# A change to a kernel

A Trainium2 kernel in raw Bass. Each change is traced through the code before it is run; then its result is given, and at the end why.

## The inputs

From the reference program:

~~~python
kernel_name = 'mk_hybrid_d1_jaxref_r8_f259c6'
~~~

The reference program's inputs, by name, type and shape:

~~~text
L0_attn_a_x: float32 [16, 256, 128]
L0_attn_a_head_dim_mask: int32 [128]
L0_attn_a_w_q: float32 [128, 128]
L0_attn_a_w_k: float32 [128, 128]
L0_attn_a_w_v: float32 [128, 128]
L0_attn_a_w_o: float32 [128, 128]
L0_attn_b_attn_W: float32 [128, 384]
L0_attn_b_attn_b: float32 [384]
L0_attn_b_out_W: float32 [128, 128]
L0_attn_b_out_b: float32 [128]
L0_ffn_router_w: float32 [128, 8]
L0_ffn_w1: float32 [8, 128, 512]
L0_ffn_b1: float32 [8, 512]
L0_ffn_w2: float32 [8, 512, 128]
L0_ffn_b2: float32 [8, 128]
L0_ffn_sw1: float32 [128, 512]
L0_ffn_sb1: float32 [512]
L0_ffn_sw2: float32 [512, 128]
L0_ffn_sb2: float32 [128]
~~~

## The kernel

This version passes the check below. Parts that the changes do not touch are left out, as marked.

~~~python
import math
from contextlib import ExitStack
import concourse.bass as bass
from concourse import mybir
ALU = mybir.AluOpType
ACT = mybir.ActivationFunctionType
AX = mybir.AxisListType
F32 = mybir.dt.float32
BF16 = mybir.dt.bfloat16
F32R = mybir.dt.float32r
I32 = mybir.dt.int32
U32 = mybir.dt.uint32
P = 128
SEQS, SEQ, D = 16, 256, 128
T = SEQS * SEQ
NT = T // P
PAIRS = SEQS // 2
# ... lines 18 to 20 left out
CH = 2
# ... lines 22 to 34 left out
MASKED = -1e30
SHARED_SCALE = 0.1
# ... lines 37 to 42 stand in the diff
DISPATCHED = 7
def need(eng, sem, value):
    if value > 0:
        eng.wait_ge(sem, value)
# ... lines 47 to 54 left out
def valid(pair):
    return 0 <= pair < PAIRS
def shifted_group(i, h, g, by):
    q = GRP * h + g + by
    return i + q // (2 * GRP), q // GRP % 2, q % GRP
class Signals:
    pass
def build(nc, x_in, hd_mask, w_q, w_k, w_v, w_o, attn_W, attn_b, out_W, out_b, router_w,
          w1, b1, w2, b2, sw1, sb1, sw2, sb2, out):
    with ExitStack() as ctx:
        def sb(name, shape, dt=F32):
            return ctx.enter_context(nc.sbuf_tensor(name, shape, dt))
        def sem(name):
            return ctx.enter_context(nc.semaphore(name))
# ... lines 69 to 75 stand in the diff
        rev = sb("rev", [P, E])
        neg_half = sb("neg_half", [P, 4])
# ... lines 78 to 104 left out
        row_add = sb("row_add", [P, SLOT_TILES])
        zs = sb("zs", [P, NT]); gx = sb("gx", [P, NT, E]); es = sb("es", [P, NT]); den = sb("den", [P, NT])
# ... lines 107 to 118 stand in the diff
            pT = shared_place.enter_context(nc.sbuf_tensor("pT", [P, 2, SEQ], F32))
            gT = shared_place.enter_context(nc.sbuf_tensor("gT", [P, SEQ], F32))
        qks = sb("qks", [P, 2, 2, 2, SEQ], F32R)
        oT = sb("oT", [P, GRP, SEQ])
        on = sb("on", [P, 2, HEADS, HD]); onT = sb("onT", [P, SEQ]); osum = sb("osum", [P, 2, HEADS])
# ... lines 124 to 126 left out
        hT = sb("hT", [P, 2, FT, CH * P])
        w1_s = [sb(f"w1_s{k}", [P, F]) for k in range(2)]
# ... lines 129 to 136 stand in the diff
        S = Signals()
        S.const_pool = sem("const_pool")
        S.const_dve = sem("const_dve")
        S.x_head = sem("x_head")
        S.x_second = sem("x_second")
        S.x_tail = sem("x_tail")
        S.w_in = sem("w_in")
        S.w_moe_in = sem("w_moe_in")
        S.bias_in = sem("bias_in")
        S.bias_tr = sem("bias_tr")
        S.bias_set = sem("bias_set")
        S.w_tr = sem("w_tr")
        S.w_trs = sem("w_trs")
        S.wfold_mm = sem("wfold_mm")
        S.wfold = sem("wfold")
# ... lines 152 to 159 stand in the diff
        S.ln_rstd = sem("ln_rstd")
        S.xn_ready = sem("xn_ready")
        S.xn_tr = sem("xn_tr")
        S.xnT_ready = sem("xnT_ready")
        S.gv_done = sem("gv_done")
        S.gT_ready = sem("gT_ready")
        S.v_ready = sem("v_ready")
        S.scores_done = sem("scores_done")
        S.max_ready = sem("max_ready")
        S.probs_ready = sem("probs_ready")
        S.probs_tr = sem("probs_tr")
        S.pT_ready = sem("pT_ready")
        S.y_done = sem("y_done")
        S.rsum_ready = sem("rsum_ready")
        S.attn_added = sem("attn_added")
        S.ln2_stats = sem("ln2_stats")
        S.ln2_mv = sem("ln2_mv")
        S.ln2_ve = sem("ln2_ve")
        S.ln2_rstd = sem("ln2_rstd")
        S.xn2_ready = sem("xn2_ready")
        S.xn2_tr = sem("xn2_tr")
        S.xn2T_ready = sem("xn2T_ready")
        S.logits_done = sem("logits_done")
        S.lead = sem("lead")
        S.exped = sem("exped")
        S.second = sem("second")
        S.counts_done = sem("counts_done")
        S.placed = sem("placed")
        S.limits = sem("limits")
        S.gated = sem("gated")
        S.slots1 = sem("slots1")
        S.slots2_even = sem("slots2_even")
        S.slots2_odd = sem("slots2_odd")
        S.xg_tr = sem("xg_tr")
        S.row_set = sem("row_set")
        S.xT_hi = sem("xT_hi")
        S.xT_ready = sem("xT_ready")
        S.w1_hi = sem("w1_hi")
        S.sw1_split = sem("sw1_split")
        S.w1_split = sem("w1_split")
        S.bias_added = sem("bias_added")
        S.h_done = sem("h_done")
        S.h_ready = sem("h_ready")
        S.yo_done = sem("yo_done")
        S.yo_ready = sem("yo_ready")
        S.w1_in0 = sem("w1_in0")
        S.w1_in1 = sem("w1_in1")
        S.y_in0 = sem("y_in0")
        S.y_in1 = sem("y_in1")
        S.comb = sem("comb")
        S.y_used = sem("y_used")
        S.tail_scaled = sem("tail_scaled")
        S.tail_half_dve = sem("tail_half_dve")
        S.tail_dve = sem("tail_dve")
        S.stored = sem("stored")
        S.wb_in = sem("wb_in")
        S.init_b = sem("init_b")
        S.tb_done = sem("tb_done")
        S.tb_ready = sem("tb_ready")
        S.qk_done = sem("qk_done")
        S.qk32_ready = sem("qk32_ready")
        S.vb_done = sem("vb_done")
# ... lines 222 to 233 stand in the diff
        S.neg_set = sem("neg_set")
        S.c_done = sem("c_done")
        S.exp_done = sem("exp_done")
        S.aff_done = sem("aff_done")
        S.pv_done = sem("pv_done")
        S.ot_ready = sem("ot_ready")
        S.otr_done = sem("otr_done")
        S.osum_ready = sem("osum_ready")
        S.on_ready = sem("on_ready")
        S.onT_done = sem("onT_done")
        S.onT_ready = sem("onT_ready")
        S.pr_done = sem("pr_done")
        S.xb_added = sem("xb_added")
        S.ob_added = sem("ob_added")
        S.v_set = sem("v_set")
# ... lines 249 to 258 stand in the diff
        def quad_pieces(l, q):
            return max(item_of_piece(l, 2 * q), item_of_piece(l, 2 * q + 1)) + 1
        def yb(w, l):
            if w < 4:
                return bank[(4, 6)[w % 2]]
            return bank[7 - w % 2]
# ... lines 265 to 267 left out
        def _(sp):
# ... lines 269 to 278 left out
            sp.dma_start(b2_b[:, :, :], b2.unsqueeze(0).broadcast_to([P, E, D])).then_inc(S.w_moe_in, 16)
            sp.dma_start(sb2_b[:, :], sb2.unsqueeze(0).broadcast_to([P, D])).then_inc(S.w_moe_in, 16)
            sp.dma_start(qkv_w[:, :, :, :].rearrange("p h c d -> p (h c d)"), attn_W).then_inc(S.wb_in, 16)
            sp.dma_start(ow[:, :], out_W).then_inc(S.wb_in, 16)
            sp.dma_start(ob_b[:, :], out_b.unsqueeze(0).broadcast_to([P, D])).then_inc(S.wb_in, 16)
# ... lines 284 to 294 left out
            def load(l, c):
# ... lines 296 to 298 left out
                rows = x_slots[CH * P * c:CH * P * (c + 1), :].rearrange("(p j) d -> p (j d)", j=CH)
                sp.dma_start(xg[:, g % RING, :, :].rearrange("p j d -> p (j d)"), rows).then_inc(gat[g % RING], 16)
# ... lines 301 to 315 left out
            def y_load(p, c):
# ... lines 317 to 358 stand in the diff
            weights(E + 1)
            rows_back(0)
            for p in range(2):
                for c in range(2):
                    y_load(p, c)
# ... lines 364 to 367 left out
            for q in range(PAIRS):
                for c in range(2):
                    rows = y_rows[c * T + 512 * q:c * T + 512 * (q + 1), :].rearrange("(t p) d -> p t d", p=P)
                    sp.dma_start(y_all[:, c, 4 * q:4 * q + 4, :], rows).then_inc(y_back[q], 16)
# ... lines 372 to 376 left out
        def _(pool):
            n_const = 0
            def const(ins):
                nonlocal n_const
                n_const += 1
                return ins.then_inc(S.const_pool, 1)
# ... lines 383 to 387 left out
            pool.wait_ge(S.const_pool, 5)
            const(pool.affine_select(out=ident[:, :], in_=ident[:, :], compare_op=ALU.not_equal, fill=1.0,
                                     base=0, pattern=[[-1, P]], channel_multiplier=1))
            const(pool.affine_select(out=before[:, :], in_=before[:, :], compare_op=ALU.is_gt, fill=0.0,
                                     base=0, pattern=[[1, P]], channel_multiplier=-1))
            const(pool.memset(ones_bf[:, :], 1.0))
            const(pool.iota(rev[:, :], [[-1, E]], base=E, channel_multiplier=0, allow_small_or_imprecise_dtypes=True))
            const(pool.memset(base_row[0:2, 0:E], 1.0))
            pool.wait_ge(S.const_pool, 10)
            const(pool.iota(base_row[0:1, 0:E], [[-CAP, E]], base=-CAP, channel_multiplier=0, allow_small_or_imprecise_dtypes=True))
            const(pool.iota(base_row[0:1, E:2 * E], [[CAP, E]], base=0, channel_multiplier=0, allow_small_or_imprecise_dtypes=True))
            const(pool.iota(first_slot[:, :], [[CAP, E]], base=0, channel_multiplier=0, allow_small_or_imprecise_dtypes=True))
            const(pool.iota(end_slot[:, :], [[CAP, E]], base=CAP, channel_multiplier=0, allow_small_or_imprecise_dtypes=True))
# ... lines 401 to 407 stand in the diff
            def rstd_of(q, n):
# ... lines 409 to 433 left out
            def scatter(l, c):
                g = NCH * l + c
                pool.wait_ge(S.yo_ready, item_of_chunk(l, c) + 1)
# ... lines 437 to 443 stand in the diff
                    pool.indirect_dma_start(y_rows, bass.IndirectOffsetOnAxis(ap=row_cur[:, g % ROWS, j:j + 1], axis=0),
# ... lines 445 to 463 left out
            def attn_b_consts():
                pool.wait_ge(S.wb_in, 16 * 4)
# ... lines 466 to 484 stand in the diff
                pool.tensor_tensor(xs, xs, ob_b[:, :].unsqueeze(1).broadcast_to([P, 4, D]), ALU.add).then_inc(S.ob_added, 1)
            def attn_b_pair(i):
                for h in range(2):
                    for g in range(GRP):
                        if h == 1 and g == 2 and valid(i + 2):
                            rstd_of(i + 2, PAIRS + i + 3)
                        t, par, gg = shifted_group(i, h, g, -2)
# ... lines 492 to 520 left out
        def _(pe):
# ... lines 522 to 524 left out
            pe.wait_ge(S.const_pool, N_CONST_POOL)
# ... lines 526 to 532 left out
            pe.matmul(bank[2][:, P:2 * P], wT[:, 2, :], wo_m[:, :], start=True, stop=True).then_inc(S.wfold_mm, 1)
# ... lines 534 to 590 left out
            def counts(n, bk):
                q = n % PAIRS
                pe.wait_ge(S.second, SECOND * (n + 1))
# ... lines 594 to 636 left out
            for i in range(-2, PAIRS):
                attn_a_pair(i)
                if i == -1:
                    pe.wait_ge(S.bias_in, 16 * 5)
                    pe.transpose(R_[:, 0:38], bias_rows[:, :], ident[0:38, 0:38]).then_inc(S.bias_tr, 1)
# ... lines 642 to 656 left out
            def first_mm(l, w):
# ... lines 658 to 669 left out
                if w < 2 and l == 0:
                    if w == 0:
                        pe.wait_ge(S.gT_ready, SEQS)
                        pe.wait_ge(S.v_ready, SEQS)
                    else:
# ... lines 675 to 681 stand in the diff
                        m = pe.matmul(bk[:, (f % 2) * 256:(f % 2) * 256 + 256], wt[:, wp, f * P:(f + 1) * P],
                                      xT_hl[:, w % 2, xp, :], start=(p == 0), stop=(p == 2))
                m.then_inc(S.h_done, 1)
            def second_mm(l, w):
# ... lines 686 to 693 left out
                if w == 0:
                    pe.wait_ge((S.probs_ready, S.ot_ready)[l], (SEQS, 2 * SEQS)[l])
                elif w == 1:
                    pe.wait_ge((S.attn_added, S.xb_added)[l], SEQS)
                elif w == 4:
                    pe.wait_ge(S.lead, LEAD * (PAIRS * (l + 1) - 1) + 2)
# ... lines 700 to 704 left out
            def moe(l, start, upto):
                last = PAIRS * (l + 1) - 1
                for w in range(start, upto):
# ... lines 708 to 715 left out
                    if w == start:
                        if l == 0:
                            pe.wait_ge(S.pT_ready, SEQS)
                            counts(last - 1, bank[5])
                        else:
                            pe.wait_ge(S.on_ready, SEQS)
                        r_transpose(last)
                    elif w == start + 2:
# ... lines 724 to 776 stand in the diff
                    need(pe, S.ot_ready, 2 * n + g // 2)
# ... lines 778 to 787 stand in the diff
            def b_transpose(t, par):
# ... lines 789 to 822 left out
            def out_project(t, par):
                n = 2 * t + par
                pe.wait_ge(S.onT_ready, n + 1)
                need(pe, S.qk32_ready, min(n + 5, SEQS))
                for qt in range(2):
                    m = pe.matmul(XB[:, qt * P:(qt + 1) * P], onT[:, qt * P:(qt + 1) * P], ow[:, :], start=True, stop=True)
                m.then_inc(S.pr_done, 1)
# ... lines 830 to 853 stand in the diff
                            if valid(i + 1):
# ... lines 855 to 857 left out
                        if g == 2:
                            if valid(i - 1):
                                out_project(i - 1, h)
# ... lines 861 to 863 left out
                                r_transpose(PAIRS + i - 2)
# ... lines 865 to 871 stand in the diff
                            pe.wait_ge(S.vb_ready, 1)
# ... lines 873 to 876 left out
                        t, par, gg = shifted_group(i, h, g, -GRP)
                        if g == 3 and valid(t):
                            if valid(i - 2):
                                if h == 0:
                                    pe.wait_ge(S.xn2T_ready, PAIRS + i - 1)
# ... lines 882 to 903 stand in the diff
                pe.wait_ge(S.lead, LEAD * (n - 1) + 2)
# ... lines 905 to 908 left out
                out_project(t, 1)
# ... lines 910 to 921 left out
        def _(act):
            for dst, src in ((wq, w_q), (wk, w_k), (wv, w_v), (wo, w_o)):
                act.dma_start(dst[:, :], src).then_inc(S.w_in, 16)
# ... lines 925 to 932 left out
            act.activation(wT[:, :, :].rearrange("p a d -> p (a d)"), bank[1][:, 0:3 * P], ACT.Copy).then_inc(S.w_trs, 1)
            RT_, GV_, SC_, PT_, R_ = bank[0], bank[1], bank[3:5], bank[5], bank[7]
            def xnT_copy(n):
# ... lines 936 to 938 left out
                act.activation(xnT[:, n % 2, :], RT_[:, 0:SEQ], ACT.Copy).then_inc(S.xnT_ready, 1)
            def v_copy(n):
                need(act, S.y_done, n - 1)
                act.activation(v_s[:, n % 2, :, :].rearrange("p a d -> p (a d)"), GV_[:, SEQ:2 * SEQ], ACT.Copy).then_inc(S.v_ready, 1)
# ... lines 943 to 950 left out
            def g_copy(n):
                act.wait_ge(S.gv_done, n + 1)
                need(act, S.scores_done, n)
                act.activation(gT[:, :], GV_[:, 0:SEQ], ACT.Copy).then_inc(S.gT_ready, 1)
            def p_copy(n):
                act.wait_ge(S.probs_tr, n + 1)
                need(act, S.y_done, n)
                act.activation(pT[:, :, :].rearrange("p a k -> p (a k)"), PT_[:, :], ACT.Copy).then_inc(S.pT_ready, 1)
            def r_copy(n):
                act.wait_ge(S.xn2_tr, n + 1)
                t = 4 * (n % PAIRS)
                act.activation(xnT_all[:, t * P:(t + 4) * P], R_[:, :], ACT.Copy).then_inc(S.xn2T_ready, 1)
            def gate_exps(n):
                q = n % PAIRS
                act.wait_ge(S.lead, LEAD * n + 2)
                act.activation(G[:, 4 * q:4 * q + 4, :], S_[:, :, :], ACT.Exp).then_inc(S.exped, 1)
# ... lines 967 to 992 left out
            for i in range(-2, PAIRS):
                attn_a_pair(i)
                if i == -1:
                    act.wait_ge(S.bias_tr, 1)
                    act.activation(bias_T[:, :], R_[:, 0:38], ACT.Copy).then_inc(S.bias_set, 1)
# ... lines 998 to 1019 left out
            def scale_tail(q):
                act.wait_ge(y_back[q], 32)
                act.wait_ge(S.gated, GATES * LAYERS)
# ... lines 1023 to 1029 stand in the diff
                need(act, S.otr_done, n)
                act.activation(oT[:, 2 * half:2 * half + 2, :].rearrange("p g t -> p (g t)"), OB[:, :], ACT.Copy).then_inc(S.ot_ready, 1)
            def on_copy(t, par):
# ... lines 1033 to 1035 left out
                act.activation(onT[:, :], XB[:, 0:SEQ], ACT.Copy).then_inc(S.onT_ready, 1)
            def bt_copy(t, par):
# ... lines 1038 to 1040 left out
                act.activation(xnT[:, par, :], ZB[:, 0:SEQ], ACT.Copy).then_inc(S.tb_ready, 1)
            def qk_bias(t, par):
# ... lines 1043 to 1045 left out
                act.activation(qk32[:, 0, :], XB[:, 0:SEQ], ACT.Identity, bias=bq_s[:, 0:1], scale=HD ** -0.5)
                act.activation(qk32[:, 1, :], XB[:, SEQ:2 * SEQ], ACT.Identity, bias=bias_T[:, 37:38]).then_inc(S.qk32_ready, 1)
# ... lines 1048 to 1060 stand in the diff
                need(act, S.pv_done, GRP * (n - 1))
                act.activation(v_ext[:, par, :, :, 0:HD], v_s[:, par, :, :].rearrange("p k (h d) -> p k h d", d=HD), ACT.Copy
                               ).then_inc(S.v_set, 1)
            def attn_b_pair(i):
                for h in range(2):
                    for g in range(GRP):
                        t, par, gg = shifted_group(i, h, g, -GRP)
# ... lines 1068 to 1075 left out
                            qk_bias(i + 1, h)
                        if i == -1 and h == 0 and g == 2:
# ... lines 1078 to 1086 stand in the diff
                        if g == 3 and h == 1 and valid(i - 2):
                            gate_exps(PAIRS + i - 2)
                        t, par, gg = shifted_group(i, h, g, GRP)
                        if g == 3 and valid(t):
# ... lines 1091 to 1097 stand in the diff
                exps_b(t, 1, 3)
                r_copy(n - 1)
# ... lines 1100 to 1112 left out
        def _(dve):
# ... lines 1114 to 1157 left out
            def lead(n, k):
                q, done = n % PAIRS, LEAD * n + k
                if k == 0:
                    dve.wait_ge(S.logits_done, n + 1)
                    dve.tensor_reduce(r1[:, :], logits, AX.X, ALU.max).then_inc(S.lead, 1)
                    return
                dve.wait_ge(S.lead, done)
                if k == 1:
                    need(dve, S.exped, n)
                    dve.tensor_tensor(S_[:, :, :], logits, over_e(r1[:, :]), ALU.subtract).then_inc(S.lead, 1)
                elif k == 2:
                    dve.scalar_tensor_tensor(out=t1[:, :, :], in0=S_[:, :, :], scalar=0.0, in1=rev_b, op0=ALU.is_ge, op1=ALU.mult
                                             ).then_inc(S.lead, 1)
                elif k == 3:
                    dve.tensor_reduce(r2[:, :], t1[:, :, :], AX.X, ALU.max).then_inc(S.lead, 1)
                else:
                    dve.tensor_tensor(MK[:, 4 * q:4 * q + 4, E:2 * E], t1[:, :, :], over_e(r2[:, :]), ALU.is_equal).then_inc(S.lead, 1)
            def second(n, k):
                q, done = n % PAIRS, SECOND * n + k
                mk = MK[:, 4 * q:4 * q + 4, :]
                if k == 0:
                    dve.wait_ge(S.exped, n + 1)
                    dve.wait_ge(S.lead, LEAD * (n + 1))
                    dve.scalar_tensor_tensor(out=t2[:, :, :], in0=mk[:, :, E:2 * E], scalar=0.5, in1=G[:, 4 * q:4 * q + 4, :],
                                             op0=ALU.is_lt, op1=ALU.mult).then_inc(S.second, 1)
                    return
                dve.wait_ge(S.second, done)
                if k == 1:
                    dve.tensor_reduce(r3[:, :], t2[:, :, :], AX.X, ALU.max).then_inc(S.second, 1)
                elif k == 2:
                    dve.tensor_tensor(t3[:, :, :], t2[:, :, :], over_e(r3[:, :]), ALU.is_equal).then_inc(S.second, 1)
                elif k == 3:
                    dve.tensor_tensor(t3[:, :, :], t3[:, :, :], rev_b, ALU.mult).then_inc(S.second, 1)
                elif k == 4:
                    dve.tensor_reduce(r4[:, :], t3[:, :, :], AX.X, ALU.max).then_inc(S.second, 1)
                elif k == 5:
                    dve.tensor_tensor(mk[:, :, 0:E], t3[:, :, :], over_e(r4[:, :]), ALU.is_equal).then_inc(S.second, 1)
                elif k == 6:
                    dve.tensor_reduce(cnt[:, :], mk.rearrange("p t e -> p e t"), AX.X, ALU.add).then_inc(S.second, 1)
                else:
                    need(dve, S.counts_done, n)
                    new, old = acc[:, n % 2, :], acc[:, (n + 1) % 2, :]
                    if q == 0:
                        dve.tensor_copy(new, cnt[:, :]).then_inc(S.second, 1)
                    else:
                        dve.tensor_tensor(new, old, cnt[:, :], ALU.add).then_inc(S.second, 1)
# ... lines 1204 to 1287 left out
            def maxes(n):
                par = n % 2
                dve.wait_ge(S.scores_done, n + 1)
                dve.tensor_reduce(negmax[:, par, :], SC_[par][:, :].rearrange("p (q k) -> p q k", q=2), AX.X, ALU.max,
                                  negate=True).then_inc(S.max_ready, 1)
# ... lines 1293 to 1371 left out
            for i in range(-2, PAIRS):
                if i == -1:
# ... lines 1374 to 1381 left out
                    dve.tensor_copy(m_vo[:, :], bank[2][:, P:2 * P]).then_inc(S.wfold, 1)
# ... lines 1383 to 1405 left out
            def y_copy(l, w):
                n, p = ITEMS * l + w, piece_of(l, w)
                rows = yb(w, l)[:, 0:CH * P].rearrange("p (a d) -> p a d", a=CH)
# ... lines 1409 to 1484 left out
            def combine(q, c):
# ... lines 1486 to 1490 left out
                for j in range(4):
                    t = 4 * q + j
# ... lines 1493 to 1512 stand in the diff
                                  ALU.subtract).then_inc(S.hilo_done, 1)
            def v_bias(t, par):
# ... lines 1515 to 1517 left out
                dve.tensor_tensor(v_s[:, par, :, :], ZB[:, 0:SEQ].rearrange("p (k d) -> p k d", k=2),
# ... lines 1519 to 1533 left out
            def add_out(t, par):
# ... lines 1535 to 1538 left out
                dve.tensor_tensor(xs, xs, XB[:, 0:SEQ].rearrange("p (k d) -> p k d", k=2), ALU.add).then_inc(S.xb_added, 1)
# ... lines 1540 to 1546 left out
            def attn_b_pair(i):
                for h in range(2):
# ... lines 1549 to 1556 stand in the diff
                            placed(PAIRS + i - 3, 1, MB)
# ... lines 1558 to 1561 left out
                        if g == 3 and valid(i - 1):
# ... lines 1563 to 1578 stand in the diff
                            placed(PAIRS + i - 3, 3, MB)
                            placed(PAIRS + i - 3, 4, MB)
                        if first:
                            lead(PAIRS + i - 2, 2)
# ... lines 1583 to 1610 left out
            def attn_b_end():
# ... lines 1612 to 1632 left out
                dve.wait_ge(S.xb_added, SEQS)
# ... lines 1634 to 1669 left out
~~~

## The check

Each version is built for the chip and then run in the instruction-level simulator with its race detector on. The run must end, and the outputs must be finite and agree with the reference within bounds. A version can fail by a data race, a semaphore race, a deadlock, NaN or inf, wrong values, a read of memory that it has not written, or a refusal by the build. The simulator fills memory that was never written with NaN and refuses most reads of bytes that still belong to an earlier tile.

## Change 1, to the kernel above

~~~diff
--- before.py
+++ after.py
@@ -37,6 +37,9 @@
 HEADS, HD = 16, 8
 GRP = HEADS // 4
 LAYERS = 2
+PARTS = 3
+QK_LOADS = 2 * PARTS * GRP
+UNITS = GRP * SEQS
 LEAD, SECOND, PLACED = 5, 8, 5
 LIMITS, GATES = 7, 14
 START = 3
@@ -69,7 +72,8 @@
         x_slots = nc.dram_tensor("x_slots", [E * CAP, XR], F32).ap()
         y_rows = nc.dram_tensor("y_rows", [2 * T, D], F32).ap()
         qk_rows = nc.dram_tensor("qk_rows", [2, P, 2, 2, SEQ], F32).ap()
-        bank = [ctx.enter_context(nc.psum_tensor(f"bank{k}", [P, 512], F32)) for k in range(8)]
+        front_banks = ctx.enter_context(nc.psum_tensor("front_banks", [P, 4, 512], F32))
+        bank = [front_banks[:, k, :] for k in range(4)] + [ctx.enter_context(nc.psum_tensor(f"bank{k}", [P, 512], F32)) for k in range(4, 8)]
         ident = sb("ident", [P, P])
         before = sb("before", [P, P], BF16)
         ones_bf = sb("ones_bf", [P, P], BF16)
@@ -107,12 +111,12 @@
         gk = sb("gk", [P, 2, NT]); gate = sb("gate", [P, 2, NT])
         with ExitStack() as shared_place:
             y_all = shared_place.enter_context(nc.sbuf_tensor("y_all", [P, 2, NT, D], F32))
-        bdk = sb("bdk", [P, 2, GRP, 4, SEQ], F32R)
+        kh = sb("kh", [P, 3, GRP, SEQ], F32R); qh = sb("qh", [P, 3, GRP, SEQ], F32R)
+        v_ext = sb("v_ext", [P, 2, 2, HEADS, 32])
         with ExitStack() as shared_place:
             xg = shared_place.enter_context(nc.sbuf_tensor("xg", [P, RING, CH, XR], F32))
             yo = shared_place.enter_context(nc.sbuf_tensor("yo", [P, RING, CH, D], F32))
-        pt = sb("pt", [P, 2, 3, 512])
-        qc = sb("qc", [P, 2, GRP, SEQ], F32R)
+        pt = sb("pt", [P, 2, 2, 3, 2, P])
         qk32 = sb("qk32", [P, 2, SEQ])
         with ExitStack() as shared_place:
             probs = shared_place.enter_context(nc.sbuf_tensor("probs", [P, 2, 2, SEQ], F32))
@@ -129,8 +133,7 @@
         w2_s = [sb(f"w2_s{k}", [P, FT, D]) for k in range(2)]
         row_cur = sb("row_cur", [P, ROWS, CH], U32)
         yab = sb("yab", [P, 2, 4, D])
-        v_ext = sb("v_ext", [P, 2, 2, HEADS, 32])
-        negp = sb("negp", [P, 2, 2, P])
+        negp = sb("negp", [P, 2, P]); negs = sb("negs", [P, 2, P], F32R)
         cmask = sb("cmask", [P, P], F32R); ident_r = sb("ident_r", [P, P], F32R)
         qkv_w = sb("qkv_w", [P, HEADS, 3, HD]); w3 = sb("w3", [P, 3, HEADS, HD]); ow = sb("ow", [P, D])
         bv_b = sb("bv_b", [P, HEADS, HD]); ob_b = sb("ob_b", [P, D]); bq_s = sb("bq_s", [P, 1])
@@ -152,8 +155,6 @@
         S.zero_set = sem("zero_set")
         S.slots_zeroed = sem("slots_zeroed")
         S.rows_zeroed = sem("rows_zeroed")
-        S.bdk_zeroed = sem("bdk_zeroed")
-        S.bdk_ones = sem("bdk_ones")
         S.ln_stats = sem("ln_stats")
         S.ln_mv = sem("ln_mv")
         S.ln_ve = sem("ln_ve")
@@ -222,12 +223,6 @@
         S.vb_ready = sem("vb_ready")
         S.hilo_hi = sem("hilo_hi")
         S.hilo_done = sem("hilo_done")
-        S.qks_stored0 = sem("qks_stored0")
-        S.qks_stored1 = sem("qks_stored1")
-        S.bdk_in0 = sem("bdk_in0")
-        S.bdk_in1 = sem("bdk_in1")
-        S.qc_in0 = sem("qc_in0")
-        S.qc_in1 = sem("qc_in1")
         S.a_done = sem("a_done")
         S.amax_done = sem("amax_done")
         S.negT_done = sem("negT_done")
@@ -249,10 +244,13 @@
         gat = [sem(f"loaded{k}") for k in range(RING)]
         sca = [sem(f"scattered{k}") for k in range(RING)]
         y_back = [sem(f"y_back{k}") for k in range(PAIRS)]
+        qks_stored = [sem(f"qks_stored{k}") for k in range(2)]
+        qk_in = [sem(f"qk_in{k}") for k in range(3)]
+        neg_in = [sem(f"neg_in{k}") for k in range(4)]
         slots2 = (S.slots2_even, S.slots2_odd)
         x_rows = x_in.rearrange("b (h p) d -> p (b h) d", p=P)
         out_rows = out.rearrange("b (h p) d -> p (b h) d", p=P)
-        N_CONST_POOL = 19
+        N_CONST_POOL = 18
         block = ctx.enter_context(nc.Block())
         TAIL_SCALE = {52: (0, 1), 53: (2, 3), 54: (4, 5), 55: (6, 7)}
         TAIL_STEP = {53: (0, 1), 54: (2, 3), 55: (4, 5)}
@@ -317,42 +315,40 @@
                 need(sp, (S.comb, S.y_used)[c], p)
                 rows = y_rows[c * T + 512 * p:c * T + 512 * (p + 1), :].rearrange("(t q) d -> q t d", q=P)
                 sp.dma_start(yab[:, c, :, :], rows).then_inc(y_in[c], 16)
-            def restack(t, par):
+            def split_heads(t, par):
                 n = 2 * t + par
-                rows_stored, k_in, q_in = ((S.qks_stored0, S.bdk_in0, S.qc_in0), (S.qks_stored1, S.bdk_in1, S.qc_in1))[par]
                 sp.wait_ge(S.hilo_done, n + 1)
-                need(sp, k_in, 16 * 12 * t)
-                need(sp, q_in, 48 * t)
-                sp.dma_start(qk_rows[par], qks[:, par, :, :, :].bitcast(F32)).then_inc(rows_stored, 16)
-                sp.wait_ge(rows_stored, 16 * t + 16)
-                need(sp, S.c_done, 3 * GRP * (n - 1))
+                need(sp, qk_in[(n - 2) % 3], 16 * QK_LOADS * ((n - 2) // 3 + 1))
+                sp.dma_start(qk_rows[par], qks[:, par, :, :, :].bitcast(F32)).then_inc(qks_stored[par], 16)
+                sp.wait_ge(qks_stored[par], 16 * t + 16)
+                need(sp, S.c_done, 2 * GRP * (n - 2))
                 rows = qk_rows[par].rearrange("(g r) a b t -> r g a b t", g=GRP)
-                for part, half in enumerate((0, 1, 0)):
-                    for j in range(4):
-                        r = HD * j
-                        sp.dma_start(bdk[32 * part + r:32 * part + r + HD, par, :, j, :].bitcast(F32), rows[r:r + HD, :, half, 1, :]
-                                     ).then_inc(k_in, 16)
-                for part, half in enumerate((0, 0, 1)):
-                    sp.dma_start(qc[32 * part:32 * part + 32, par, :, :].bitcast(F32), rows[:, :, half, 0, :]).then_inc(q_in, 16)
+                for dst, which, halves in ((kh, 1, (0, 1, 0)), (qh, 0, (0, 0, 1))):
+                    for part, half in enumerate(halves):
+                        for j in range(4):
+                            r = 32 * j + HD * part
+                            sp.dma_start(dst[r:r + HD, n % 3, :, :].bitcast(F32), rows[HD * j:HD * j + HD, :, half, which, :]
+                                         ).then_inc(qk_in[n % 3], 16)
+            def neg_rows(t, par, g):
+                n, U = 2 * t + par, 2 * GRP * t + GRP * par + g
+                sp.wait_ge(S.neg_set, U + 1)
+                need(sp, S.c_done, 2 * (U - 3))
+                for c in range(2):
+                    sp.dma_start(qh[8 * PARTS:P:32, n % 3, g, c * P:c * P + P].bitcast(F32), negs[c:P:32, g % 2, :].bitcast(F32)).then_inc(neg_in[U % 4], 16)
             def attn_b_pair(i):
                 for h in range(2):
-                    if valid(i + 3):
-                        y_load(i + 3, h)
-                    if valid(i + 1):
-                        restack(i + 1, h)
+                    for g in range(GRP):
+                        if valid(i):
+                            neg_rows(i, h, g)
+                        if g == 1 and valid(i + 3):
+                            y_load(i + 3, h)
+                        if g == 2 and valid(i + 1):
+                            split_heads(i + 1, h)
             weights(0)
             weights(1)
             sp.dma_start(y_rows.rearrange("(p a r) d -> p a (r d)", p=P, a=8), zeros[:, 0:8 * D].unsqueeze(1).broadcast_to([P, 8, 8 * D])
                          ).then_inc(S.rows_zeroed, 16)
             sp.wait_ge(S.rows_zeroed, 16)
-            sp.dma_start(bdk[:, :, :, :, :].bitcast(F32).rearrange("p a g j t -> p (a g j t)"), y_rows.rearrange("(p r) d -> p (r d)", p=P)
-                         ).then_inc(S.bdk_zeroed, 16)
-            sp.wait_ge(S.bdk_zeroed, 16)
-            sp.wait_ge(S.const_pool, N_CONST_POOL)
-            for par in range(2):
-                for j in range(4):
-                    r = 96 + HD * j
-                    sp.dma_start(bdk[r:r + 1, par, :, j, :].bitcast(F32), oT[0:1, :, :]).then_inc(S.bdk_ones, 16)
             sp.wait_ge(S.slots_zeroed, 16)
             chunk_loads(0)
             weights(E)
@@ -401,7 +397,6 @@
             const(pool.iota(slot_id[:, :], [[CH * P, NCH], [1, CH]], base=0, channel_multiplier=CH, allow_small_or_imprecise_dtypes=True))
             const(pool.iota(xr[:, :, D:D + 1], [[P, NT], [0, 1]], base=0, channel_multiplier=1, allow_small_or_imprecise_dtypes=True))
             const(pool.memset(xr[:, :, D + 1:XR], 0.0))
-            const(pool.memset(oT[0:1, :, :], 1.0))
             const(pool.affine_select(out=cmask[:, :], in_=cmask[:, :], compare_op=ALU.is_ge, fill=MASKED,
                                      base=0, pattern=[[-1, P]], channel_multiplier=1))
             assert n_const == N_CONST_POOL, n_const
@@ -437,7 +432,7 @@
                 pool.wait_ge(S.row_set, g + 1)
                 if c == 0:
                     if l == 0:
-                        pool.wait_ge(S.bdk_zeroed, 16)
+                        pool.wait_ge(S.rows_zeroed, 16)
                     else:
                         pool.wait_ge(S.y_used, PAIRS)
                 for j in range(CH):
@@ -466,19 +461,18 @@
                 for c in range(3):
                     pool.tensor_copy(w3[:, c, :, :], qkv_w[:, :, c, :])
                 pool.tensor_copy(ident_r[:, :], ident[:, :])
-                pool.memset(negp[:, :, :, :], 0.0)
+                pool.memset(kh[:, :, :, :].bitcast(F32), 1.0)
+                pool.memset(negp[:, :, :], 0.0)
                 pool.memset(v_ext[:, :, :, :, 0:HD], 0.0)
                 pool.memset(v_ext[:, :, :, :, HD + 1:32], 0.0)
                 pool.memset(v_ext[:, :, :, :, HD:HD + 1], 1.0).then_inc(S.init_b, 1)
             def causal(t, par, g):
                 U = 2 * GRP * t + GRP * par + g
-                pool.wait_ge(S.exp_done, 3 * U + 3)
-                first = pt[:, g % 2, 0:2, :].rearrange("p u (j q) -> p (u j) q", j=2)[:, :, 0:P]
-                second = pt[:, g % 2, 2, :].rearrange("p (j q) -> p j q", j=4)
-                for blk in (first, second):
-                    a = pool.affine_select(out=blk, in_=blk, compare_op=ALU.is_ge, fill=0.0, base=0,
-                                           pattern=[[0, 4], [1, P]], channel_multiplier=-1)
-                a.then_inc(S.aff_done, 1)
+                for k in range(2):
+                    pool.wait_ge(S.exp_done, 2 * U + k + 1)
+                    blk = pt[:, g % 2, 1 - k, 0:2, :, :].rearrange("p c j q -> p (c j) q")
+                    pool.affine_select(out=blk, in_=blk, compare_op=ALU.is_ge, fill=0.0, base=0,
+                                       pattern=[[0, 4], [1, P]], channel_multiplier=-1).then_inc(S.aff_done, 1)
             def add_ob(i):
                 pool.wait_ge(S.xn_ready, PAIRS + i + 1)
                 xs = x[:, 4 * i:4 * i + 4, :]
@@ -675,7 +669,7 @@
                         pe.wait_ge(S.placed, PLACED * (PAIRS - 3) + 1)
                         pe.wait_ge(S.probs_ready, SEQS - 1)
                 if w < 2 and l == 1:
-                    pe.wait_ge((S.amax_done, S.exp_done)[w], 3 * GRP * SEQS)
+                    pe.wait_ge(S.exp_done, 2 * UNITS - w)
                 for f in range(FT):
                     bk = HB[2 * (w % 2) + f // 2]
                     for p, (wp, xp) in enumerate(((1, 0), (0, 1), (0, 0))):
@@ -724,53 +718,54 @@
                         counts(last, bank[5])
                     if c == -1:
                         x_tr(l, 0)
-            AB, CB, OB, MB, XB, ZB = bank[0:2], bank[2:4], bank[4], bank[5], bank[6], bank[7]
-            def pass1(t, par, g, k):
-                U = 2 * GRP * t + GRP * par + g
-                if k == 0:
-                    if g == 0:
-                        pe.wait_ge((S.qc_in0, S.qc_in1)[par], 48 * t + 48)
-                        pe.wait_ge((S.bdk_in0, S.bdk_in1)[par], 16 * 12 * (t + 1))
-                        if U == 0:
-                            pe.wait_ge(S.bdk_ones, 16 * 8)
-                bk, qt = AB[(g + k) % 2], min(k, 1)
-                need(pe, S.amax_done, 3 * U + k - 1)
-                q = qc[0:96, par, g, qt * P:qt * P + P]
-                if k == 0:
-                    pe.matmul(bk[:, :], q, bdk[0:96, par, g, :, 0:P], start=True, stop=False)
-                    m = pe.matmul(bk[:, :], ident_r[:, :], cmask[:, :].unsqueeze(1).broadcast_to([P, 4, P]),
-                                  start=False, stop=True)
-                else:
-                    pe.matmul(bk[:, :], q, bdk[0:96, par, g, 2 * k - 2:2 * k, :], start=True, stop=False)
-                    m = pe.matmul(bk[:, :].rearrange("p (j k) -> p j k", j=2)[:, :, P:SEQ], ident_r[:, :],
-                                  cmask[:, :].unsqueeze(1).broadcast_to([P, 2, P]), start=False, stop=True)
-                m.then_inc(S.a_done, 1)
+            OB, MB, XB, ZB = bank[4:8]
+            def scores(t1, p1, g1, t2, p2, g2, k):
+                U1, U2 = 2 * GRP * t1 + GRP * p1 + g1, 2 * GRP * t2 + GRP * p2 + g2
+                n1, n2 = 2 * t1 + p1, 2 * t2 + p2
+                first, second = (2 * k, 2 * k + 1), (2 - 2 * k, 3 - 2 * k)
+                if valid(t1):
+                    if g1 == 0 and k == 0:
+                        pe.wait_ge(qk_in[n1 % 3], 16 * QK_LOADS * (n1 // 3 + 1))
+                    need(pe, S.amax_done, 2 * (U1 - 1) + k + 1)
+                    need(pe, S.exp_done, 2 * (U1 - 3) + k)
+                if valid(t2):
+                    if k == 0:
+                        pe.wait_ge(neg_in[U2 % 4], 32 * (U2 // 4 + 1))
+                    pe.wait_ge(S.amax_done, min(2 * (U2 + 3) + k, 2 * UNITS))
+                    need(pe, S.exp_done, 2 * (U2 - 1) + k + 1)
+                for wide in (True, False):
+                    if valid(t1):
+                        for j in first:
+                            q = qh[32 * j:32 * j + 8 * PARTS, n1 % 3, g1, :]
+                            keys = kh[32 * j:32 * j + 8 * PARTS, n1 % 3, g1, :]
+                            if wide:
+                                pe.matmul(bank[j][:, P:3 * P], q[:, P:SEQ], keys, start=True, stop=False)
+                            else:
+                                pe.matmul(bank[j][:, 0:P], q[:, 0:P], keys[:, 0:P], start=False, stop=False)
+                    if valid(t2):
+                        for j in second:
+                            q = qh[32 * j:32 * j + 8 * PARTS + 1, n2 % 3, g2, :]
+                            keys = kh[32 * j:32 * j + 8 * PARTS + 1, n2 % 3, g2, :]
+                            if wide:
+                                m = pe.matmul(bank[j][:, P:3 * P], keys[:, 0:P], q, start=True, stop=True)
+                            else:
+                                m = pe.matmul(bank[j][:, 0:P], keys[:, P:SEQ], q[:, P:SEQ], start=True, stop=True)
+                if valid(t2):
+                    m.then_inc(S.c_done, 1)
+                if valid(t1):
+                    for j in first:
+                        m = pe.matmul(bank[j][:, 0:3 * P].rearrange("p (c k) -> p c k", c=3)[:, 0:3:2, :], ident_r[:, :],
+                                      cmask[:, :].unsqueeze(1).broadcast_to([P, 2, P]), start=False, stop=True)
+                    m.then_inc(S.a_done, 1)
             def neg_transpose(t, par, g):
                 U = 2 * GRP * t + GRP * par + g
-                pe.wait_ge(S.amax_done, 3 * U + 3)
+                pe.wait_ge(S.amax_done, 2 * U + 2)
                 need(pe, S.neg_set, U)
-                for qt in range(2):
-                    m = pe.transpose(MB[:, qt * P:qt * P + P], negp[:, g % 2, qt, :], ident[:, :])
-                m.then_inc(S.negT_done, 1)
-            def pass2(t, par, g, k):
-                U = 2 * GRP * t + GRP * par + g
-                if k == 0:
-                    pe.wait_ge(S.neg_set, U + 1)
-                bk = CB[(g + k) % 2]
-                need(pe, S.exp_done, 3 * U + k - 1)
-                if k < 2:
-                    for j in range(2):
-                        m = pe.matmul(bk[:, j * SEQ:j * SEQ + SEQ], bdk[:, par, g, 2 * k + j, 0:P], qc[:, par, g, :],
-                                      start=True, stop=True)
-                else:
-                    for j in range(4):
-                        m = pe.matmul(bk[:, j * P:j * P + P], bdk[:, par, g, j, P:SEQ], qc[:, par, g, P:SEQ],
-                                      start=True, stop=True)
-                m.then_inc(S.c_done, 1)
+                pe.transpose(MB[:, 0:P], negp[:, g % 2, :], ident[:, :]).then_inc(S.negT_done, 1)
             def values(t, par, g):
                 n = 2 * t + par
                 U = GRP * n + g
-                pe.wait_ge(S.aff_done, U + 1)
+                pe.wait_ge(S.aff_done, 2 * U + 2)
                 if g == 0:
                     pe.wait_ge(S.v_set, n + 1)
                 if g % 2 == 0:
@@ -778,10 +773,7 @@
                 c0 = (g % 2) * SEQ
                 for kt in range(2):
                     for j in range(4):
-                        if kt == 0:
-                            rhs = pt[:, g % 2, j // 2, (j % 2) * SEQ:(j % 2) * SEQ + SEQ]
-                        else:
-                            rhs = pt[:, g % 2, 2, j * P:j * P + P]
+                        rhs = pt[:, g % 2, j // 2, 0, j % 2, :] if kt else pt[:, g % 2, j // 2, 1:3, j % 2, :]
                         m = pe.matmul(OB[32 * j:32 * j + 32, c0 + kt * P:c0 + SEQ], v_ext[:, par, kt, 4 * g + j, :], rhs,
                                       start=(kt == 0), stop=(kt == 1))
                 m.then_inc(S.pv_done, 1)
@@ -830,24 +822,12 @@
             def attn_b_pair(i):
                 for h in range(2):
                     for g in range(GRP):
-                        g1, g2, g3 = (shifted_group(i, h, g, -k) for k in (1, 2, 3))
+                        ahead, behind, g3 = (shifted_group(i, h, g, k) for k in (1, -2, -3))
+                        scores(*ahead, *behind, 0)
                         if valid(i):
-                            pass1(i, h, g, 0)
-                        if valid(g1[0]):
                             if g == 3 and h == 0 and valid(i - 3):
                                 pe.wait_ge(S.placed, PLACED * (PAIRS + i - 3) + 1)
-                            neg_transpose(*g1)
-                        if valid(i):
-                            pass1(i, h, g, 1)
-                        if valid(g2[0]):
-                            pass2(*g2, 0)
-                            pass2(*g2, 1)
-                        if valid(i):
-                            pass1(i, h, g, 2)
-                        if valid(g3[0]):
-                            values(*g3)
-                        if valid(g2[0]):
-                            pass2(*g2, 2)
+                            neg_transpose(i, h, g)
                         if g == 0:
                             if valid(i - 1):
                                 on_transpose(i - 1, h)
@@ -865,7 +845,7 @@
                             if valid(i - 2) and h == 1:
                                 r_logits(PAIRS + i - 2)
                             if valid(i - 3) and h == 0:
-                                pe.wait_ge(S.neg_set, min(2 * GRP * i + g, GRP * SEQS))
+                                pe.wait_ge(S.neg_set, min(2 * GRP * i + g + 1, UNITS))
                                 counts(PAIRS + i - 3, MB)
                         if i == -1 and h == 0 and g == 2:
                             first_mm(0, ITEMS - 1)
@@ -882,22 +862,22 @@
                                 else:
                                     pe.wait_ge(S.lead, LEAD * (PAIRS + i - 2) + 2)
                             o_back(t, par)
+                        scores(*ahead, *behind, 1)
+                        if valid(g3[0]):
+                            values(*g3)
             def attn_b_end():
                 t, n = PAIRS - 1, 2 * PAIRS - 1
-                neg_transpose(t, 1, 3)
-                pass2(t, 1, 2, 0)
-                pass2(t, 1, 2, 1)
+                scores(PAIRS, 0, 1, t, 1, 2, 0)
                 values(t, 1, 1)
-                pass2(t, 1, 2, 2)
+                scores(PAIRS, 0, 1, t, 1, 2, 1)
                 on_transpose(t, 0)
-                pass2(t, 1, 3, 0)
-                pass2(t, 1, 3, 1)
+                scores(PAIRS, 0, 2, t, 1, 3, 0)
                 values(t, 1, 2)
-                pass2(t, 1, 3, 2)
+                scores(PAIRS, 0, 2, t, 1, 3, 1)
                 r_transpose(n - 1)
                 counts(n - 2, MB)
+                out_project(t, 0)
                 first_mm(1, 0)
-                out_project(t, 0)
                 r_logits(n - 1)
                 values(t, 1, 3)
                 first_mm(1, 1)
@@ -1023,7 +1003,7 @@
                 for t in range(4 * q, 4 * q + 4):
                     a = act.activation(y_all[:, 1, t, :], y_all[:, 1, t, :], ACT.Copy, scale=gate[:, 1, t:t + 1])
                 a.then_inc(S.tail_scaled, 1)
-            AB, CB, OB, MB, XB, ZB = bank[0:2], bank[2:4], bank[4], bank[5], bank[6], bank[7]
+            OB, MB, XB, ZB = bank[4:8]
             def o_copy(t, par, half):
                 n = 2 * t + par
                 act.wait_ge(S.pv_done, GRP * n + 2 * half + 2)
@@ -1048,13 +1028,17 @@
             def neg_copy(t, par, g):
                 U = 2 * GRP * t + GRP * par + g
                 act.wait_ge(S.negT_done, U + 1)
-                act.activation(qc[96:P, par, g, :], MB[96:P, 0:SEQ], ACT.Copy).then_inc(S.neg_set, 1)
+                need(act, neg_in[(U - 2) % 4], 32 * ((U - 2) // 4 + 1))
+                act.activation(negs[:, g % 2, :], MB[:, 0:P], ACT.Copy).then_inc(S.neg_set, 1)
             def exps_b(t, par, g):
                 U = 2 * GRP * t + GRP * par + g
                 need(act, S.pv_done, U - 1)
-                for k in range(3):
-                    act.wait_ge(S.c_done, 3 * U + k + 1)
-                    act.activation(pt[:, g % 2, k, :], CB[(g + k) % 2][:, :], ACT.Exp).then_inc(S.exp_done, 1)
+                for k in range(2):
+                    first = 2 - 2 * k
+                    act.wait_ge(S.c_done, 2 * U + k + 1)
+                    act.activation(pt[:, g % 2, 1 - k, :, :, :].rearrange("p c j q -> p j c q"),
+                                   front_banks[:, first:first + 2, 0:3 * P].rearrange("p j (c q) -> p j c q", c=3), ACT.Exp
+                                   ).then_inc(S.exp_done, 1)
             def place_v(t, par):
                 n = 2 * t + par
                 act.wait_ge(S.vb_ready, n + 1)
@@ -1078,9 +1062,8 @@
                             silus(0, ITEMS - 1)
                         if g == 3 and h == 0 and valid(i - 2):
                             r_copy(PAIRS + i - 2)
-                        t, par, gg = shifted_group(i, h, g, -1)
-                        if valid(t):
-                            neg_copy(t, par, gg)
+                        if valid(i):
+                            neg_copy(i, h, g)
                         t, par, gg = shifted_group(i, h, g, -2)
                         if valid(t):
                             exps_b(t, par, gg)
@@ -1091,7 +1074,6 @@
                             place_v(t, par)
             def attn_b_end():
                 t, n = PAIRS - 1, 2 * PAIRS - 1
-                neg_copy(t, 1, 3)
                 exps_b(t, 1, 2)
                 on_copy(t, 0)
                 o_copy(t, 1, 0)
@@ -1493,20 +1475,20 @@
                     a = dve.scalar_tensor_tensor(out=x[:, t, :], in0=yab[:, c, j, :], scalar=gate[:, c, t:t + 1],
                                                  in1=x[:, t, :], op0=ALU.mult, op1=ALU.add)
                 a.then_inc((S.comb, S.y_used)[c], 1)
-            AB, CB, OB, MB, XB, ZB = bank[0:2], bank[2:4], bank[4], bank[5], bank[6], bank[7]
+            MB, XB, ZB = bank[5:8]
             def max_b(t, par, g, k):
                 U = 2 * GRP * t + GRP * par + g
                 if k == 0:
                     need(dve, S.negT_done, U - 1)
-                dve.wait_ge(S.a_done, 3 * U + k + 1)
-                heads, first = (4, 0) if k == 0 else (2, 2 * k - 2)
-                dst = negp[:, g % 2, min(k, 1), 96:P].rearrange("p (j r) -> p j r", r=8)[:, first:first + heads, 0]
-                dve.tensor_reduce(dst, AB[(g + k) % 2][:, :].rearrange("p (j k) -> p j k", j=heads), AX.X, ALU.max,
-                                  negate=True).then_inc(S.amax_done, 1)
+                dve.wait_ge(S.a_done, 2 * U + k + 1)
+                dst = negp[:, g % 2, :].rearrange("p (j r) -> p j r", r=32)[:, 2 * k:2 * k + 2, :]
+                both = front_banks[:, 2 * k:2 * k + 2, :]
+                dve.tensor_reduce(dst[:, :, 0], both[:, :, 0:P], AX.X, ALU.max, negate=True)
+                dve.tensor_reduce(dst[:, :, 1], both[:, :, P:3 * P], AX.X, ALU.max, negate=True).then_inc(S.amax_done, 1)
             def split(t, par):
                 n = 2 * t + par
                 dve.wait_ge(S.qk32_ready, n + 1)
-                need(dve, (S.qks_stored0, S.qks_stored1)[par], 16 * t)
+                need(dve, qks_stored[par], 16 * t)
                 dve.tensor_copy(qks[:, par, 0, :, :], qk32[:, :, :]).then_inc(S.hilo_hi, 1)
                 dve.wait_ge(S.hilo_hi, n + 1)
                 dve.tensor_tensor(qks[:, par, 1, :, :], qk32[:, :, :], qks[:, par, 0, :, :].bitcast(F32),
@@ -1549,8 +1531,9 @@
                     for g in range(GRP):
                         first = valid(i - 2) and h == 1 and g == 3
                         again = valid(i - 3) and h == 0
-                        if valid(i):
-                            max_b(i, h, g, 0)
+                        n1 = shifted_group(i, h, g, 1)
+                        if valid(n1[0]):
+                            max_b(*n1, 0)
                         if again and g < 2:
                             second(PAIRS + i - 3, 4 * g)
                         if again and g == 3:
@@ -1563,16 +1546,14 @@
                             add_out(i - 1, h)
                         if first:
                             lead(PAIRS + i - 2, 0)
-                        if valid(i):
-                            max_b(i, h, g, 1)
+                        if valid(n1[0]):
+                            max_b(*n1, 1)
                         if again and g < 2:
                             second(PAIRS + i - 3, 4 * g + 1)
                         if again and g == 3:
                             placed(PAIRS + i - 3, 2, MB)
                         if first:
                             lead(PAIRS + i - 2, 1)
-                        if valid(i):
-                            max_b(i, h, g, 2)
                         if again and g < 2:
                             second(PAIRS + i - 3, 4 * g + 2)
                         if again and g == 3:
~~~

### Trace

1. Hunks in order.
- Constants: `PARTS = 3`, so `QK_LOADS` = 24, and `UNITS` = 64.
- PSUM: banks 0-3 become one tensor `front_banks`; `bank[k]` for k < 4 is a slice of it.
- SBUF: `bdk` and `qc` go; `kh`, `qh` (three slots) and a moved `v_ext` come; `pt`, `negp` are reshaped; `negs` is new.
- Semaphores: eight out, nine in (`qks_stored`, `qk_in`, `neg_in`); `N_CONST_POOL` is 18.
- SP: `restack` becomes `split_heads`, `neg_rows` is new, the zero and ones loads of `bdk` go.
- Pool: `oT` memset out, `kh` memset in, `causal` works per half.
- PE: `scores` merges `pass1` and `pass2`; `neg_transpose`, `values`, `attn_b_pair`, `attn_b_end` and one moe wait change.
- ACT: `neg_copy`, `exps_b` and the place of `neg_copy`.
- DVE: `max_b` has two halves and runs one unit ahead.

2. Space. `y_all` is 2·32·128·4 = 32 KiB. In its place stand `kh` 12 KiB, `qh` 12 KiB, `v_ext` 8 KiB: exactly 32 KiB. `pt` remains 12 KiB and `qc`'s 8 KiB goes, which moves what follows by 8 KiB relative to `xg`/`yo`. `RING` and `XR` are left out, so that overlay cannot be summed.

3. Constants. One `const(...)` is removed and 19 becomes 18; the waits for 5 and 10 stand before it. `bdk_zeroed` on Pool becomes `rows_zeroed`, which SP's DMA raises by 16. Closed.

4. Are the operands of `scores` right? `q` and `keys` start at partition 32j with 24 or 25 rows, so head j is row group j and writes bank j only. The wide product (`start=True`) covers columns P:3P; the narrow one has `start=False` on 0:P. The Trainium skill's PSUM page says a `first_mm` matmul clears the bits of the whole bank, so the narrow one overwrites. The mask adds to c = 0 and c = 2, which are query 0 × key 0 and query 1 × key 1, the two diagonal blocks. Closed.

5. Row 24. `kh` is set to 1.0 everywhere and the loads cover rows 32j to 32j+23, leaving row 32j+24 at 1.0. `negp` column 32j+c holds minus the maximum of head j, query tile c; after the transpose it is partition 32j+c. `negs[c:P:32, ...]` goes to `qh[24:P:32, ..., c*P:c*P+P]`. The addresses agree.

6. Do `neg_in` and `qk_in` mix increments? Unit U uses `neg_in[U % 4]`, two DMAs, 32. SP waits `c_done` 2(U-3), so U-4 is finished, and PE waited on that unit's `neg_in` first. For `negs`, ACT waits for U-2's load. `qk_in[n % 3]` gets 24·16 = 384 per n; before n = 3, SP has waited at n = 2 for `qk_in[0]` ≥ 384. The slot is free by `c_done` 8(n-2), which ends at n-3. Closed.

7. Banks. Take U1 = 10, U2 = 7. For k = 0 the first pass writes banks 0,1 and needs `exp_done` ≥ 14, both halves of unit 6; the second pass writes banks 2,3 and needs `amax_done` ≥ 20, both halves of unit 9. For k = 1 the first pass goes to banks 2,3 after `exp_done` ≥ 15, and the second to 0,1 after `amax_done` ≥ 21. `max_b` reads 2k:2k+2 and `exps_b` reads from 2-2k, the same pairs. No collision.

8. `pt` order. c = 0 is key tile 1 × query tile 1; c = 1,2 are key tile 0 × both query tiles. `values` takes c = 0 for `kt` = 1 and 1:3 otherwise; `causal` masks c = 0 and 1, the diagonal ones. Values are right.

9. First trips. PE at (-1,1,3) has `ahead` = (0,0,0) and waits `qk_in[0]` ≥ 384; SP issues it at (-1,0,2). U1 = 4 is reached at (0,0,3), its split at (-1,1,2). The DVE line that calls `split` is left out, but the printed order leaves room.

10. PE now runs `scores(..., 0)`, then every mid-step job, then `scores(..., 1)`. Previously all three `pass1` parts stood before those jobs, `neg_transpose` apart. Can a mid-step wait depend on something an engine does only after seeing half 1? At g = 3, h = 0 PE waits `xn2T_ready`, from `r_copy`, which ACT places before `neg_copy` and `exps_b`; PE issued its transpose at g = 2. That one closes.

11. At g = 3, h = 1 with i ≥ 2, PE runs `pe.wait_ge(S.lead, LEAD * (PAIRS + i - 2) + 2)`, then `o_back(t, par)`, then `scores(*ahead, *behind, 1)`. For i = 2: n = 8, so the wait is `lead` ≥ 42. Here t = 2 from `shifted_group(2, 1, 3, -4)`, which is valid, so the wait is executed.

12. Who raises `lead` to 42? Units 0 to 7 give 5·8 = 40. `lead(8, 0)` gives 41 and `lead(8, 1)` gives 42. On DVE both sit under `first = valid(i - 2) and h == 1 and g == 3`, in this same step (2,1,3). The printed order there is `max_b(*n1, 0)`, later `lead(PAIRS + i - 2, 0)`, then `max_b(*n1, 1)`, then `lead(PAIRS + i - 2, 1)`.

13. What does `max_b(*n1, 1)` wait for? `n1` = `shifted_group(2, 1, 3, 1)` = (3, 0, 0), so U = 24. The line `dve.wait_ge(S.a_done, 2 * U + k + 1)` asks for 50. `a_done` rises once per `scores` call with valid t1: units 0 to 23 give 48, and `scores` k = 0 of this step gives 49. The fiftieth increment is in `scores(*ahead, *behind, 1)`, which stands after the `lead` wait on PE.

14. The cycle: PE waits for `lead` 42; DVE cannot issue `lead(8, 1)` before `max_b(3, 0, 0, 1)`; that waits for `a_done` 50; PE issues it only after its wait. Could `lead(8, ...)` run sooner? Its logits come from `r_logits(PAIRS + i - 2)`, PE step (2,1,2), and DVE's first such call is at (2,1,3). Could the `else` belong elsewhere? Its indentation matches `if h == 0`, so h = 1 takes it. No other engine raises `lead` or `a_done` in the printed code. The old order was sound because `pass1(i, h, g, 1)` preceded `o_back`.

15. Remaining places. In `attn_b_end` t1 is invalid; the `amax_done` wait is capped at 128 and `first_mm(1, 0)` waits `exp_done` 128, which `exps_b(t, 1, 3)` supplies after `pv_done` ≥ 62. Nothing fails there, and it lies after the cycle.

16. The PE/DVE cycle at (2,1,3) holds on every schedule, since each queue is in order and all four lines are fixed. Nothing certain was found before it. The unseen `xg`/`yo` overlay is only possible. The forecast is a deadlock in the second attention layer, at pair 2.

Verdict before the run: it deadlocks (chance of passing: 4 in 100).

### Result

The version deadlocked.

~~~text
DeadlockException: Deadlock detected!
simulate(): machine quiescent with 21 timeline(s) still parked — deadlock:
  core 0 I-10620: parked on SemWait { wait: SyncWait { sync_type: semaphore, id: 189, ant_name: Some("c_done"), wait_mode: sem_ge_imm, wait_value: Some(44), wait_reg: None }, receive_overhead_ns: 8 }
  core 0 I-13330: parked on SemWait { wait: SyncWait { sync_type: semaphore, id: 185, ant_name: Some("a_done"), wait_mode: sem_ge_imm, wait_value: Some(50), wait_reg: None }, receive_overhead_ns: 7 }
  core 0 I-1897: parked on SemWait { wait: SyncWait { sync_type: semaphore, id: 190, ant_name: Some("exp_done"), wait_mode: sem_ge_imm, wait_value: Some(44), wait_reg: None }, receive_overhead_ns: 35 }
[cut]
~~~

## Trying a fix

Steps 11 to 14 found it: DVE's `max_b` is parked on `a_done` 50 ahead of `lead(8, 1)`. `c_done` 44 (ACT, unit 21, half 1) and `exp_done` 44 (Pool) follow from it. The repair must issue `lead` 42 before that wait; no PE order changes.

~~~diff
--- before.py
+++ after.py
@@ -1547,4 +1547,5 @@
                         if first:
                             lead(PAIRS + i - 2, 0)
+                            lead(PAIRS + i - 2, 1)
                         if valid(n1[0]):
                             max_b(*n1, 1)
@@ -1553,6 +1554,4 @@
                         if again and g == 3:
                             placed(PAIRS + i - 3, 2, MB)
-                        if first:
-                            lead(PAIRS + i - 2, 1)
                         if again and g < 2:
                             second(PAIRS + i - 3, 4 * g + 2)
~~~

`lead(8, 1)` needs `lead` 41 and `exped` 8, both owed to earlier work, so PE passes `o_back` and issues the fiftieth `a_done`. The jobs it overtakes under `again` need h = 0, while `first` needs h = 1. No count or space changes. The risk left is a fault that the deadlock hid: a wait in a left-out line at another step, or the unseen overlay of `xg` and `yo`. Chance of passing: 82 in 100.

The patched version passed the check.

The run confirms that the deadlock is gone and that the check passes; the patched version was not run on a chip. The patch cures the fault: DVE issues the 42nd `lead` ahead of the wait it stood behind. It keeps the whole change, and gives up only that `max_b(*n1, 1)` now follows that subtraction at these steps. That `exped` 8 comes from earlier work rests on left-out lines.

## Why change 1 failed

Each engine issues its waits in program order, so no increment may stand behind a wait that needs it. The rule comes from the code with the message. In the kernel before, every `pass1` part preceded `o_back`, so DVE's maxima did not depend on PE's wait there. A chip would hang too (not run): the Trainium skill, in its page on debugging hangs, names an unsatisfiable set of semaphore waits as a cause.

The trace in hindsight. The forecast was right, by the real cause, and steps 11 to 14 decided it.

Step 4 is false in part: "the narrow one has `start=False` on 0:P" holds for the first pass only. The second pass issues its narrow product with `start=True`. That is harmless here, since nothing accumulates in that bank before the next `start=True` and clearing the bits leaves the data.

Steps 10 and 14 place the transpose and `r_logits` at g = 2, which rests partly on left-out lines. The patched version's pass settles the open `xg`/`yo` overlay and the `split` order as far as the simulator check goes.

To carry over. When a producer's work is split around other jobs on one engine, list every wait between the halves and check that its increment does not stand, on any engine, behind a wait that needs the second half, directly or through other waits.
